# A change to a kernel

A Trainium2 kernel in Tile for eight cores. Each change is traced through the code before it is run; then its result is given, and at the end why.

## The inputs

From the reference program:

~~~python
kernel_name = 'mk_adj_preln_d4_adj_r2_cc2d4e'
~~~

The reference program's inputs, by name, type and shape, before any split over the cores:

~~~text
x: bfloat16 [8, 1024, 128]
adj: bfloat16 [8, 1024, 1024]
L0_gnn_eps: bfloat16 [1]
L0_gnn_W1: bfloat16 [128, 256]
L0_gnn_b1: bfloat16 [256]
L0_gnn_W2: bfloat16 [256, 128]
L0_gnn_b2: bfloat16 [128]
L1_gnn_W: bfloat16 [128, 128]
L1_gnn_b: bfloat16 [128]
L2_gnn_W_q: bfloat16 [128, 128]
L2_gnn_W_k: bfloat16 [128, 128]
L2_gnn_W_v: bfloat16 [128, 128]
L2_gnn_W_e: bfloat16 [8, 1]
L2_gnn_W_o: bfloat16 [128, 128]
L3_gnn_W: bfloat16 [4, 128, 128]
L3_gnn_w1: bfloat16 [4, 128]
L3_gnn_b1: bfloat16 [4]
L3_gnn_w2: bfloat16 [4, 128]
L3_gnn_b2: bfloat16 [4]
L3_gnn_alpha: bfloat16 [4]
L3_gnn_bias: bfloat16 [4, 128]
~~~

## The kernel

This version passes the check below.

~~~python
import concourse.bass as bass
import concourse.tile as tile
from concourse import mybir
from concourse.masks import make_identity
from concourse.kernels.custom_comms.mesh import tile_mesh_allgather_device
F32 = mybir.dt.float32
BF = mybir.dt.bfloat16
ALU = mybir.AluOpType
ACT = mybir.ActivationFunctionType
AX = mybir.AxisListType
P = 128
NT = 8
N = 1024
D = 128
HW = 512
def input_shard_spec():
    core = ("core_a", "core_b", "hbm")
    return {"x": (core, None, None), "adj": (core, None, None)}
def kernel(tc, ins, outs):
    nc = tc.nc
    out = outs[0]
    from contextlib import ExitStack
    with ExitStack() as st:
        cp = st.enter_context(tc.tile_pool(name="const", bufs=1))
        wk = st.enter_context(tc.tile_pool(name="work", bufs=2))
        sm = st.enter_context(tc.tile_pool(name="small", bufs=4))
        ps = st.enter_context(tc.tile_pool(name="psum", bufs=1, space=bass.MemoryType.PSUM))
        ET_ = mybir.EngineType
        body(ExitStack, gather, tc, nc, ins, out, cp, wk, sm, ps, lambda: tc.manual_schedule(engines={ET_.PE, ET_.Activation, ET_.DVE}))
def body(ExitStack, send, tc, nc, ins, out, cp, wk, sm, ps, manual):
    V, S, G, T = nc.vector, nc.scalar, nc.gpsimd, nc.tensor
    def big(dt=F32, shape=None):
        return ps.tile(shape or [P, 1024], dt, name="S", tag="S", bufs=3)
    def small(dt=F32, shape=None, tag=None):
        return ps.tile(shape or [P, 512], dt, name="A", tag="A", bufs=2)
    idb = cp.tile([P, P], BF, name="idb")
    make_identity(nc, idb[:])
    ones = cp.tile([P, P], BF, name="ones")
    G.memset(ones[:], 1.0)
    epsc = cp.tile([P, 1], F32, name="epsc")
    V.memset(epsc[:], 1e-5)
    wrm = cp.tile([P, HW], BF, name="wrm")
    V.memset(wrm[:], 0.001)
    S.preload_act_table_set("natural_log_exp_and_others")
    xb = cp.tile([P, NT, D], BF, name="xb", tag="xb")
    xin = ins["x"][0].rearrange("(a p b) d -> p a b d", a=2, p=P, b=4)
    adj = ins["adj"][0].rearrange("(a p b) m -> a b p m", a=2, p=P, b=4)
    adjN = cp.tile([P, NT, N], BF, name="adjN", tag="adjN")
    W1 = cp.tile([P, 256], BF, name="W1")
    W2 = cp.tile([P, 2, D], BF, name="W2")
    L1W = cp.tile([P, D], BF, name="L1W")
    Wqkvo = cp.tile([P, 4, D], BF, name="Wqkvo")
    W3 = cp.tile([P, 4, D], BF, name="W3")
    sv = cp.tile([P, 23], BF, name="sv")
    b2 = cp.tile([P, D], BF, name="b2")
    l1b = cp.tile([P, D], BF, name="l1b")
    biasb = cp.tile([P, 512], BF, name="biasb")
    w12 = cp.tile([P, 2, 4], BF, name="w12")
    def ld(o, i):
        nc.sync.dma_start(out=o, in_=i)
    def lda(t):
        ld(adjN[:, t, :], adj[t // 4, t % 4])
    ld(xb[:].rearrange("p (a b) d -> p a b d", a=2), xin)
    lda(0)
    ld(sv[:, 0:1], ins["L0_gnn_eps"][:].partition_broadcast(P))
    lda(1)
    ld(sv[:, 1:3], ins["L0_gnn_b1"].rearrange("(k p) -> p k", p=P))
    lda(2)
    ld(b2[:], ins["L0_gnn_b2"][:].partition_broadcast(P))
    lda(3)
    ld(W1[:], ins["L0_gnn_W1"][:, :])
    lda(4)
    ld(W2[:], ins["L0_gnn_W2"].rearrange("(k p) d -> p k d", p=P))
    lda(5)
    lda(6)
    lda(7)
    ld(L1W[:], ins["L1_gnn_W"][:, :])
    for i, nm in enumerate(("q", "k", "v", "o")):
        ld(Wqkvo[:, i, :], ins["L2_gnn_W_" + nm][:, :])
    ld(l1b[:], ins["L1_gnn_b"][:].partition_broadcast(P))
    ld(sv[:, 3:11], ins["L2_gnn_W_e"].rearrange("h o -> (h o)").partition_broadcast(P))
    ld(sv[:, 11:15], ins["L3_gnn_alpha"][:].partition_broadcast(P))
    b12 = cp.tile([P, 8], BF, name="b12")
    G.memset(b12[:], 0.0)
    ld(b12[0:1, 0:4], ins["L3_gnn_b1"].rearrange("(o h) -> o h", o=1))
    ld(b12[1:2, 0:4], ins["L3_gnn_b2"].rearrange("(o h) -> o h", o=1))
    ld(W3[:], ins["L3_gnn_W"].rearrange("h f o -> f h o"))
    ld(w12[:, 0, :], ins["L3_gnn_w1"].rearrange("h o -> o h"))
    ld(w12[:, 1, :], ins["L3_gnn_w2"].rearrange("h o -> o h"))
    ld(biasb[:], ins["L3_gnn_bias"].rearrange("h o -> (h o)").partition_broadcast(P))
    xs = cp.tile([P, NT, D], F32, name="xs")
    def ln_bn1(src, t0, nt):
        bss = []
        for t in range(t0, t0 + nt):
            bs = sm.tile([P, 6], F32, name="bs", bufs=9)
            V.bn_stats(out=bs[:], in_=src[:, t, :])
            bss.append(bs)
        return bss
    def ln_ag(bss):
        mv = sm.tile([P, NT, 2], F32, name="mv")
        for k in range(len(bss)):
            V.bn_aggr(out=mv[:, k, :], in_=bss[k][:])
        return mv
    def ln_bn(src, t0, nt):
        return ln_ag(ln_bn1(src, t0, nt))
    def ln_rs(mv, nt):
        lnv = sm.tile([P, NT], F32, name="lnv")
        S.activation(lnv[:, :nt], mv[:, :nt, 1], ACT.Ln, bias=epsc[:])
        rs = sm.tile([P, NT], F32, name="rs")
        S.activation(rs[:, :nt], lnv[:, :nt], ACT.Exp, scale=-0.5)
        return rs
    def ln_nm(mv, rs, t0, nt, extra=None):
        if extra is not None:
            V.tensor_tensor(rs[:, :nt], rs[:, :nt], extra[:, t0:t0 + nt], op=ALU.mult)
        nm = sm.tile([P, NT], F32, name="nm")
        V.scalar_tensor_tensor(nm[:, :nt], mv[:, :nt, 0], -1.0, rs[:, :nt], op0=ALU.mult, op1=ALU.mult)
        return nm
    def ln_apply(dst, src, t0, nt, rs, nm, nact=2):
        ys = []
        for k in range(nt):
            t = t0 + k
            if k < nact:
                S.activation(dst[:, t, 0:D], src[:, t, :], ACT.Relu, bias=nm[:, k:k + 1], scale=rs[:, k:k + 1])
            else:
                y = sm.tile([P, D], F32, name="lny")
                V.tensor_scalar(y[:], src[:, t, :], rs[:, k:k + 1], nm[:, k:k + 1], op0=ALU.mult, op1=ALU.add)
                ys.append((t, y))
        for t, y in ys:
            V.tensor_scalar(dst[:, t, 0:D], y[:], 0.0, None, op0=ALU.max)
    h0 = cp.tile([P, NT, D], BF, name="h0", tag="hA")
    adjT = cp.tile([P, NT, N], BF, name="adjT")
    svf = cp.tile([P, 23], F32, name="svf")
    eps1, we, al = svf[:, 0:1], svf[:, 3:11], svf[:, 11:15]
    b1 = svf[:, 1:3]
    epsI = cp.tile([P, P], BF, name="epsI")
    weI = cp.tile([P, 8, P], BF, name="weI")
    wT = cp.tile([P, 5, D], BF, name="wT")
    o1 = cp.tile([P, 2, N], BF, name="o1", tag="zp")
    h1 = cp.tile([P, NT, D], BF, name="h1")
    h0T = cp.tile([P, N], BF, name="h0T", tag="h0T")
    deg = cp.tile([P, NT], F32, name="deg")
    dpos = cp.tile([P, NT], F32, name="dpos")
    dinv = cp.tile([P, NT], F32, name="dinv")
    amax = cp.tile([P, NT], BF, name="amax")
    G.tensor_copy(out=svf[:, 0:3], in_=sv[:, 0:3])
    G.tensor_tensor(xs[:], xb[:], b2[:].unsqueeze(1).to_broadcast([P, NT, D]), op=ALU.add)
    def colblk(a, t, b):
        return a[:, t, :].rearrange("p (a q b) -> p a b q", a=2, q=P, b=4)[:, b // 4, b % 4, :]
    def Tst(t):
        pt = small(BF, [P, NT, P])
        for b in range(NT):
            T.transpose(pt[:, b, :], colblk(adjN, t, b), idb[:])
        return pt
    def Tev(t, pt):
        if t % 2 == 0:
            S.copy(out=adjT[:, :, t * P:(t + 1) * P], in_=pt[:])
        else:
            V.tensor_copy(out=adjT[:, :, t * P:(t + 1) * P], in_=pt[:])
    pag = big()
    pdb = big(F32, [P, 2, 512])
    pcc = big(F32, [P, NT, D])
    def Ast(c):
        c0 = c * 256
        pa = pag[:, c0:c0 + 256]
        for m in range(NT):
            T.matmul(pa, lhsT=h0[:, m, :], rhs=adjT[:, m, c0:c0 + 256], start=(m == 0), stop=(m == NT - 1))
            if m < 2:
                T.matmul(pag[:, c0 + m * P:c0 + (m + 1) * P], lhsT=h0[:, 2 * c + m, :], rhs=epsI[:], start=False, stop=False, skip_group_check=True)
    def Aev(c):
        c0 = c * 256
        S.copy(out=h0T[:, c0:c0 + 256], in_=pag[:, c0:c0 + 256])
    def Dmm(c):
        for t in (2 * c, 2 * c + 1):
            for m in range(NT):
                T.matmul(pdb[:, 0, t:t + 1], lhsT=adjT[:, m, t * P:(t + 1) * P], rhs=ones[:, 0:1], start=(m == 0), stop=(m == NT - 1))
    def Dst():
        V.tensor_scalar(deg[:], pdb[:, 0, 0:NT], 1.0, None, op0=ALU.add)
        V.tensor_scalar(dpos[:], deg[:], 0.0, None, op0=ALU.is_gt)
        V.tensor_scalar(dinv[:], deg[:], 1e-18, None, op0=ALU.max)
        S.activation(dinv[:], dinv[:], ACT.Ln)
        S.activation(dinv[:], dinv[:], ACT.Exp, scale=-0.5)
    def Dfin():
        V.tensor_tensor(dinv[:], dinv[:], dpos[:], op=ALU.mult)
    def Bst(c):
        c0 = c * 256
        pa = pdb[:, 1, :].rearrange("p (k n) -> p k n", k=2)
        for k in range(2):
            T.matmul(pa[:, k, :], lhsT=W1[:, k * P:(k + 1) * P], rhs=h0T[:, c0:c0 + 256], start=True, stop=True)
        S.activation(o1[:, 0, c0:c0 + 256], pa[:, 0, :], ACT.Relu, bias=b1[:, 0:1])
        V.tensor_scalar(o1[:, 1, c0:c0 + 256], pa[:, 1, :], b1[:, 1:2], 0.0, op0=ALU.add, op1=ALU.max)
    def Cst(c):
        cs = slice(2 * c, 2 * c + 2)
        for t in (2 * c, 2 * c + 1):
            for k in range(2):
                T.matmul(pcc[:, t, :], lhsT=o1[:, k, t * P:(t + 1) * P], rhs=W2[:, k, :], start=(k == 0), stop=(k == 1))
        V.tensor_tensor(xs[:, cs, :], xs[:, cs, :], pcc[:, cs, :], op=ALU.add)
    def Mx(t):
        m1 = wk.tile([P, 512], BF, name="m1")
        V.tensor_tensor(m1[:], adjN[:, t, 0:512], adjN[:, t, 512:1024], op=ALU.max)
        m2 = wk.tile([P, 256], BF, name="m2")
        V.tensor_tensor(m2[:], m1[:, 0:256], m1[:, 256:512], op=ALU.max)
        V.reduce_max(amax[:, t:t + 1], m2[:], axis=AX.X)
    qkw = cp.tile([P, 2, 2, 4, 32], BF, name="qkw")
    G.memset(qkw[:], 0.0)
    wTr = wT[:].rearrange("p w (g h d) -> p w g h d", g=2, h=4)
    a1T = cp.tile([P, N], BF, name="a1T", tag="aggT")
    h2 = cp.tile([P, NT, D], BF, name="h2", tag="hA")
    h2T = cp.tile([P, N], BF, name="h2T")
    qk = cp.tile([P, 2, 2, N], BF, name="qk", tag="qk")
    vx = cp.tile([P, NT, 8, 17], BF, name="vx")
    maskT = cp.tile([P, NT, N], BF, name="maskT")
    def mask(j):
        V.tensor_scalar(maskT[:, j, :], adjT[:, j, :], 0.0, None, op0=ALU.not_equal)
    def warm(n, ps_):
        for _ in range(n):
            T.matmul(ps_, lhsT=wrm[:, 0:P], rhs=wrm[:], start=True, stop=True)
    def early():
        warm(8, pdb[:, 1, :])
        p0 = Tst(0)
        p1 = Tst(1)
        m0 = ln_bn(xb, 0, 4)
        s0 = ln_rs(m0, 4)
        m1 = ln_bn(xb, 4, 4)
        n0 = ln_nm(m0, s0, 0, 4)
        ln_apply(h0, xb, 0, 4, s0, n0)
        s1 = ln_rs(m1, 4)
        warm(2, pdb[:, 1, :])
        Tev(0, p0)
        n1 = ln_nm(m1, s1, 4, 4)
        Tev(1, p1)
        ln_apply(h0, xb, 4, 4, s1, n1)
        p2 = Tst(2)
        p3 = Tst(3)
        V.scalar_tensor_tensor(epsI[:], idb[:], eps1, idb[:], op0=ALU.mult, op1=ALU.add)
        Tev(2, p2)
        Tev(3, p3)
        Ast(0)
        p4 = Tst(4)
        Aev(0)
        p5 = Tst(5)
        Tev(4, p4)
        Tev(5, p5)
        Bst(0)
        Ast(1)
        p6 = Tst(6)
        Aev(1)
        Cst(0)
        p7 = Tst(7)
        Tev(6, p6)
        Tev(7, p7)
        Bst(1)
        bA = ln_bn1(xs, 0, 2)
        Ast(2)
        Aev(2)
        Cst(1)
        Dmm(0)
        Bst(2)
        bA += ln_bn1(xs, 2, 2)
        Ast(3)
        Aev(3)
        Dmm(1)
        Cst(2)
        Bst(3)
        Dmm(2)
        Dmm(3)
        bB = ln_bn1(xs, 4, 2)
        Dst()
        mA = ln_ag(bA)
        sA = ln_rs(mA, 4)
        Dfin()
        Cst(3)
        nA = ln_nm(mA, sA, 0, 4, dinv)
        pw = small(BF, [P, NT, P])
        T.transpose(pw[:, 4, :], L1W[:], idb[:])
        for i in range(4):
            T.transpose(pw[:, i, :], Wqkvo[:, i, :], idb[:])
        warm(5, pdb[:, 1, :])
        ln_apply(h1, xs, 0, 4, sA, nA, 3)
        bB += ln_bn1(xs, 6, 2)
        mB = ln_ag(bB)
        sB = ln_rs(mB, 4)
        S.copy(out=wT[:], in_=pw[:, 0:5, :])
        pa1 = big()
        def agg1(m):
            for nh in range(2):
                T.matmul(pa1[:, nh * HW:(nh + 1) * HW], lhsT=h1[:, m, :], rhs=adjT[:, m, nh * HW:(nh + 1) * HW], start=(m == 0), stop=(m == NT - 1))
            if m < 7:
                T.matmul(pa1[:, m * P:(m + 1) * P], lhsT=h1[:, m, :], rhs=idb[:], start=False, stop=False, skip_group_check=True)
            if m == 6:
                T.matmul(pa1[:, 7 * P:8 * P], lhsT=h1[:, 7, :], rhs=idb[:], start=False, stop=False, skip_group_check=True)
        for m in range(4):
            agg1(m)
        nB = ln_nm(mB, sB, 4, 4, dinv)
        ln_apply(h1, xs, 4, 4, sB, nB)
        for m in range(4, NT):
            agg1(m)
        V.tensor_scalar(qkw[:, 0, :, :, 0:16], wTr[:, 0], 0.25, None, op0=ALU.mult)
        V.tensor_copy(out=qkw[:, 1, :, :, 0:16], in_=wTr[:, 1])
        for j in range(5):
            mask(j)
        Mx(0)
        V.tensor_copy(out=a1T[:, 0:HW], in_=pa1[:, 0:HW])
        S.copy(out=a1T[:, HW:N], in_=pa1[:, HW:N])
        pl1 = big(F32, [P, NT, D])
        def W1st(hf):
            for t in range(hf * 4, hf * 4 + 4):
                T.matmul(pl1[:, t, :], lhsT=a1T[:, t * P:(t + 1) * P], rhs=wT[:, 4, :], start=True, stop=True)
        def l1t(hf, a, b, tmp=None):
            t0 = hf * 4
            if tmp is None:
                tmp = wk.tile([P, 4, D], F32, name="l1tmp", bufs=1)
            for t in range(t0 + a, t0 + b):
                V.scalar_tensor_tensor(tmp[:, t - t0, :], pl1[:, t, :], dinv[:, t:t + 1], l1b[:], op0=ALU.mult, op1=ALU.add)
            return tmp
        def l1x(hf, tmp):
            hs = slice(hf * 4, hf * 4 + 4)
            V.scalar_tensor_tensor(xs[:, hs, :], tmp[:], 0.0, xs[:, hs, :], op0=ALU.max, op1=ALU.add)
        W1st(0)
        t0_ = l1t(0, 0, 4)
        W1st(1)
        l1x(0, t0_)
        mA = ln_bn(xs, 0, 4)
        sA = ln_rs(mA, 4)
        warm(8, pdb[:, 1, :])
        t1_ = l1t(1, 0, 2)
        nA = ln_nm(mA, sA, 0, 4)
        ln_apply(h2, xs, 0, 4, sA, nA, 2)
        l1t(1, 2, 4, t1_)
        transpose_rows(h2T, h2, 0, 4)
        l1x(1, t1_)
        mB = ln_bn(xs, 4, 4)
        qkst(0, 0)
        sB = ln_rs(mB, 4)
        vst(0)
        nB = ln_nm(mB, sB, 4, 4)
        ln_apply(h2, xs, 4, 4, sB, nB, 2)
    G.tensor_copy(out=svf[:, 3:15], in_=sv[:, 3:15])
    for h in range(8):
        G.tensor_scalar(weI[:, h, :], idb[:], we[:, h:h + 1], None, op0=ALU.mult)
    G.memset(vx[:, :, :, 16:17], 1.0)
    def transpose_rows(dst, src, t0, nt, act=False):
        pt = small(BF, [P, NT, P])
        for t in range(t0, t0 + nt):
            T.transpose(pt[:, t - t0, :], src[:, t, 0:D], idb[:])
        (S.copy if act else V.tensor_copy)(out=dst[:, t0 * P:(t0 + nt) * P], in_=pt[:, :nt, :].rearrange("p a b -> p (a b)"))
    def qkst(hf, g, ws_=(0, 1)):
        sl = slice(hf * HW, (hf + 1) * HW)
        for w in ws_:
            pa = small()
            T.matmul(pa[:], lhsT=qkw[:, w, g].rearrange("p h d -> p (h d)"), rhs=h2T[:, sl], start=True, stop=True)
            if w == 0:
                V.tensor_copy(out=qk[:, g, 0, sl], in_=pa[:])
            else:
                S.copy(out=qk[:, g, 1, sl], in_=pa[:])
    def vst(hf):
        pa = small(F32, [P, 4, 8, 16])
        for q in range(4):
            t = hf * 4 + q
            T.matmul(pa[:, q].rearrange("p h d -> p (h d)"), lhsT=h2T[:, t * P:(t + 1) * P], rhs=wT[:, 2, :], start=True, stop=True)
        V.tensor_copy(out=vx[:, hf * 4:hf * 4 + 4, :, 0:16], in_=pa[:])
    amd = cp.tile([P, NT, P], BF, name="amd", tag="zm")
    amB = cp.tile([P, N], BF, name="amB", tag="h0T")
    dfT = cp.tile([P, NT, N], BF, name="dfT", tag="adjN")
    MT = cp.tile([P, NT, N], BF, name="MT")
    ET = cp.tile([P, NT, N], BF, name="ET")
    W3T = cp.tile([P, 4, D], BF, name="W3T")
    ww1 = cp.tile([P, 4, P], BF, name="ww1")
    ww1f = cp.tile([P, 4], F32, name="ww1f")
    ww2 = cp.tile([P, 8], BF, name="ww2")
    rcA = cp.tile([P, 4, 16], F32, name="rcA")
    okf = cp.tile([P, 2, 4, 8], BF, name="okf")
    okr = cp.tile([P, 2, 4, 16], BF, name="okr")
    flag = cp.tile([P, 1], mybir.dt.int32, name="flag")
    fsq = cp.tile([P, 2, 4, 8], F32, name="fsq")
    w3s = cp.tile([P, 4, D], BF, name="w3s")
    w3a = cp.tile([P, 4, D], BF, name="w3a")
    oma = cp.tile([P, 4], F32, name="oma")
    i4 = cp.tile([P, 4, P], BF, name="i4")
    G.tensor_copy(out=i4[:], in_=idb[:].unsqueeze(1).to_broadcast([P, 4, P]))
    row0 = cp.tile([P, P], BF, name="row0")
    G.memset(row0[:], 0.0)
    G.memset(row0[0:1, :], 1.0)
    qI = cp.tile([P, P], BF, name="qI")
    h3 = cp.tile([P, NT, D + 1], BF, name="h3")
    G.memset(h3[:, :, D:D + 1], 1.0)
    h3T = cp.tile([P, N], BF, name="h3T")
    fts = cp.tile([P, NT, 4, D + 1], BF, name="fts")
    rB = cp.tile([P, 4, N], BF, name="rB")
    tj = cp.tile([P, NT, 4], F32, name="tj")
    vj = cp.tile([P, NT, 4], F32, name="vj")
    def w3prep1():
        pw = small(BF, [P, NT, P])
        for h in range(4):
            T.transpose(pw[:, h, :], W3[:, h, :], idb[:])
        V.tensor_copy(out=W3T[:], in_=pw[:, 0:4, :])
    def w3prep2():
        pf = small(F32, [P, 2, 4])
        for w in range(2):
            for h in range(4):
                T.matmul(pf[:, w, h:h + 1], lhsT=W3T[:, h, :], rhs=w12[:, w, h:h + 1], start=True, stop=True)
        V.tensor_copy(out=ww1f[:], in_=pf[:, 0, :])
        V.tensor_copy(out=ww2[:, 0:4], in_=pf[:, 1, :])
        V.tensor_copy(out=ww2[:, 4:8], in_=pf[:, 0, :])
        G.tensor_copy(out=ww1[:], in_=ww1f[:].unsqueeze(2).to_broadcast([P, 4, P]))
    def w3prep3():
        V.tensor_scalar(oma[:], al, -1.0, 1.0, op0=ALU.mult, op1=ALU.add)
        for h in range(4):
            V.tensor_scalar(w3s[:, h, :], W3[:, h, :], oma[:, h:h + 1], None, op0=ALU.mult)
    def w3prep4():
        for h in range(4):
            V.tensor_scalar(w3a[:, h, :], W3[:, h, :], al[:, h:h + 1], None, op0=ALU.mult)
        V.tensor_scalar(qI[:], idb[:], 0.25, None, op0=ALU.mult)
    def amx1():
        G.tensor_copy(out=amd[:], in_=amax[:].unsqueeze(2).to_broadcast([P, NT, P]))
    def amx2(hf):
        pm = small()
        for t in range(4):
            T.matmul(pm[:, t * P:(t + 1) * P], lhsT=amd[:, hf * 4 + t, :], rhs=idb[:], start=True, stop=True)
        V.tensor_copy(out=amB[:, hf * HW:(hf + 1) * HW], in_=pm[:])
    def dft(j):
        G.tensor_tensor(dfT[:, j, :], adjT[:, j, :], amB[:], op=ALU.subtract)
    def mtq(j):
        S.activation(MT[:, j, 0:HW], dfT[:, j, 0:HW], ACT.Exp, scale=1e9)
    fill = {}
    def at(step, f):
        fill.setdefault(step, []).append(f)
    at(0, lambda: transpose_rows(h2T, h2, 4, 4, act=True))
    at(1, lambda: qkst(1, 0, (1,)))
    at(2, lambda: vst(1))
    at(1, lambda: mask(5))
    at(2, lambda: (mask(6), mask(7)))
    at(3, lambda: qkst(0, 1, (0,)))
    at(4, lambda: qkst(0, 1, (1,)))
    at(6, lambda: qkst(1, 1, (1,)))
    at(8, lambda: qkst(1, 0, (0,)))
    at(10, lambda: qkst(1, 1, (0,)))
    for i, st_ in enumerate((3, 4, 5, 7, 9, 11, 13)):
        at(st_, lambda t=1 + i: Mx(t))
    at(7, w3prep1)
    at(9, w3prep2)
    at(9, w3prep3)
    at(12, w3prep4)
    at(14, amx1)
    at(16, lambda: amx2(0))
    at(17, lambda: (amx2(1), [dft(j) for j in range(NT)]))
    for j in range(4):
        at(22 + j, lambda j=j: mtq(j))
    for i in range(5):
        at(27 + i, lambda i=i: prework(i // 2, i % 2, True))
    def epilogue(ih, att):
        t0 = ih * 4
        last = ih == 1
        ts = slice(t0, t0 + 4)
        cs = slice(t0 * P, (t0 + 4) * P)
        pt = small(BF, [P, NT, P])
        for q in range(4):
            T.transpose(pt[:, q, :], att[:, q, :], idb[:])
        yield
        aT = wk.tile([P, 4, P], BF, name="aT", bufs=1)
        V.tensor_copy(out=aT[:], in_=pt[:, 0:4, :])
        yield
        po = small(F32, [P, 4, D])
        for q in range(4):
            T.matmul(po[:, q, :], lhsT=aT[:, q, :], rhs=wT[:, 3, :], start=True, stop=True)
        yield
        V.tensor_tensor(xs[:, ts, :], xs[:, ts, :], po[:], op=ALU.add)
        yield
        mv = ln_bn(xs, t0, 4)
        yield
        yield
        rs = ln_rs(mv, 4)
        yield
        nm = ln_nm(mv, rs, t0, 4)
        ln_apply(h3, xs, t0, 4, rs, nm, 2 if last else 0)
        G.tensor_scalar(xs[:, ts, :], xs[:, ts, :], -1.0, None, op0=ALU.add)
        yield
        pt = small(BF, [P, NT, P])
        for q in range(4):
            T.transpose(pt[:, q, :], h3[:, t0 + q, 0:D], idb[:])
        yield
        V.tensor_copy(out=h3T[:, cs], in_=pt[:, 0:4, :].rearrange("p a b -> p (a b)"))
        yield
        pf2 = small(F32, [P, 4, 8])
        for q in range(4):
            T.matmul(pf2[:, q, :], lhsT=h3T[:, (t0 + q) * P:(t0 + q + 1) * P], rhs=ww2[:], start=True, stop=False)
            T.matmul(pf2[:, q, :], lhsT=ones[:], rhs=b12[:], start=False, stop=True)
        if last:
            prb = [big(F32, [P, 2, 512]) for _ in range(2)]
            for h in range(4):
                T.matmul(prb[h // 2][:, h % 2, :], lhsT=ww1[:, h, :], rhs=h3T[:, cs], start=True, stop=True)
        yield
        S.activation(vj[:, ts, :], pf2[:, :, 0:4], ACT.Exp, scale=0.2)
        S.activation(tj[:, ts, :], pf2[:, :, 0:4], ACT.Exp, scale=0.8)
        V.tensor_copy(out=fsq[:, ih], in_=pf2[:])
        V.tensor_copy(out=fts[:, ts, :, D:D + 1], in_=vj[:, ts, :].unsqueeze(3))
        yield
        if last:
            pfb = [big(F32, [P, 2, 512])]
        for h in range(4):
            if not last:
                pp = small(F32, [P, 512])
                T.matmul(pp[:], lhsT=ww1[:, h, :], rhs=h3T[:, cs], start=True, stop=True)
                yield
                S.activation(rB[:, h, cs], pp[:], ACT.Exp, scale=0.8)
                yield
        for q in range(4):
            t = t0 + q
            if last:
                if q == 2:
                    yield
                    S.activation(rB[:, 0:2, cs], prb[0][:], ACT.Exp, scale=0.8)
                    S.activation(rB[:, 2:4, cs], prb[1][:], ACT.Exp, scale=0.8)
                    yield
                    pfb.append(big(F32, [P, 2, 512]))
                pp = pfb[q // 2][:, q % 2, :]
            else:
                pt_ = small(F32, [P, 512])
                pp = pt_[:]
            T.matmul(pp, lhsT=h3T[:, t * P:(t + 1) * P], rhs=w3a[:].rearrange("p h d -> p (h d)"), start=True, stop=True)
            if not last:
                yield
                V.tensor_tensor(fts[:, t, :, 0:D], pp.rearrange("p (h d) -> p h d", h=4), vj[:, t, :].unsqueeze(2).to_broadcast([P, 4, D]), op=ALU.mult)
                yield
        if last:
            yield
            for q in range(4):
                V.tensor_tensor(fts[:, t0 + q, :, 0:D], pfb[q // 2][:, q % 2, :].rearrange("p (h d) -> p h d", h=4), vj[:, t0 + q, :].unsqueeze(2).to_broadcast([P, 4, D]), op=ALU.mult)
            yield
    def unit_u(ih, h, jp):
        isl = slice(ih * HW, (ih + 1) * HW)
        u = wk.tile([P, 2, 512], BF, name="u", tag="e", bufs=4)
        for k in range(2):
            V.tensor_scalar(u[:, k, :], rB[:, h, isl], tj[:, jp * 2 + k, h:h + 1], 1.0, op0=ALU.mult, op1=ALU.max)
        return u
    def unit_w(ih, jp, u, name, tag, bufs, pool=False):
        isl = slice(ih * HW, (ih + 1) * HW)
        w = wk.tile([P, 2, 512], BF, name=name, tag=tag, bufs=bufs)
        (G if pool else V).tensor_tensor(w[:], u[:], MT[:, jp * 2:jp * 2 + 2, isl], op=ALU.mult)
        return w
    pre = {}
    def prework(h, jp, pool=False):
        pre[h, jp] = unit_w(0, jp, unit_u(0, h, jp), "wa", "wa", 8, pool)
    ysave = nc.dram_tensor("ysave", [P, 4 * D], BF)
    mst = ExitStack()
    if True:
        mst.enter_context(manual())
        early()
        xsave = nc.dram_tensor("xsave", [P, NT * D], F32)
        nc.sync.dma_start(out=xsave[:, :], in_=xs[:].rearrange("p t d -> p (t d)"))
        pends = []
        epi = None
        cur = {}
        def flush_av():
            ih, g, j, ws = pends.pop(0)
            if j == 0:
                cur["pA"] = small(F32, [P, 4, 4, 17])
                if g == 0:
                    cur["att"] = wk.tile([P, 4, D], BF, name="att", bufs=1)
            pA, att = cur["pA"], cur["att"]
            for hh in range(4):
                for it in range(4):
                    T.matmul(pA[:, it, hh, :], lhsT=ws[hh // 2][:, hh % 2, it * P:(it + 1) * P], rhs=vx[:, j, g * 4 + hh, :], start=(j == 0 and hh == 0 and it == 0), stop=(j == NT - 1), skip_group_check=True)
            return (ih, g, pA, att) if j == NT - 1 else None
        def normalise(ih, g, pA, att):
            rc = rcA[:, ih * 2 + g, :].rearrange("p (a h o) -> p a h o", a=4, o=1)
            V.reciprocal(rc, pA[:, :, :, 16:17])
            V.tensor_tensor(att[:, :, g * 64:(g + 1) * 64].rearrange("p a (h d) -> p a h d", h=4), pA[:, :, :, 0:16], rc.to_broadcast([P, 4, 4, 16]), op=ALU.mult)
        step = 0
        s6 = [big(F32, [P, 2, 512]) for _ in range(3)]
        def bank(n):
            n %= 6
            return s6[n // 2][:, n % 2, :]
        for ih in range(2):
            isl = slice(ih * HW, (ih + 1) * HW)
            for g in range(2):
                for j in range(NT):
                    prs = [bank(4 * step + hh) for hh in range(4)]
                    for hh in range(4):
                        T.matmul(prs[hh], lhsT=weI[:, g * 4 + hh, :], rhs=adjT[:, j, isl], start=True, stop=False)
                    for hh in range(4):
                        r = 32 * hh
                        T.matmul(prs[hh], lhsT=qk[r:r + 32, g, 1, j * P:(j + 1) * P], rhs=qk[r:r + 32, g, 0, isl], start=False, stop=True, tile_position=(r, 0))
                    done = flush_av() if len(pends) == 2 else None
                    if epi is not None:
                        next(epi, None)
                    ws = []
                    for pr in range(2):
                        e = wk.tile([P, 2, 512], BF, name="e", tag="e", bufs=4)
                        for k in range(2):
                            S.activation(e[:, k, :], prs[pr * 2 + k], ACT.Exp)
                        w = wk.tile([P, 2, 512], BF, name="w", tag="w", bufs=6)
                        V.tensor_tensor(w[:], e[:], maskT[:, j, isl].unsqueeze(1).to_broadcast([P, 2, 512]), op=ALU.mult)
                        ws.append(w)
                    pends.append((ih, g, j, ws))
                    if epi is not None and next(epi, 1) == 1:
                        epi = None
                    if done:
                        normalise(*done)
                        if done[1] == 1:
                            epi = epilogue(done[0], done[3])
                            cur["skip"] = True
                    for f in fill.get(step, []):
                        f()
                    if cur.pop("skip", False):
                        pass
                    step += 1
                    if done and done[1] == 1:
                        first = epi
                        def lead(gen):
                            yield
                            yield from gen
                        epi = lead(first)
        flush_av()
        for _ in epi or ():
            pass
        normalise(*flush_av())
        epi = epilogue(1, cur["att"])
        def mt(j):
            sl_ = slice(0, N) if j >= 4 else slice(HW, N)
            S.activation(MT[:, j, sl_], dfT[:, j, sl_], ACT.Exp, scale=1e9)
        todo = [(h, jp) for h in range(4) for jp in range(2)][5:]
        next(epi)
        for j in range(6):
            mt(j)
        next(epi)
        next(epi)
        wps = big(F32, [P, 2, 512])
        warm(8, wps[:, 0, :])
        u0 = unit_u(0, *todo[0])
        next(epi)
        next(epi)
        next(epi)
        next(epi)
        pre[todo[0]] = unit_w(0, todo[0][1], u0, "wa", "wa", 8)
        next(epi)
        next(epi)
        u1 = unit_u(0, *todo[1])
        next(epi)
        next(epi)
        pre[todo[1]] = unit_w(0, todo[1][1], u1, "wa", "wa", 8)
        next(epi)
        u2 = unit_u(0, *todo[2])
        pre[todo[2]] = unit_w(0, todo[2][1], u2, "wa", "wa", 8)
        next(epi)
        next(epi)
        mt(6)
        mt(7)
        for _ in epi:
            pass
        base = cp.tile([P, NT, 4, D], BF, name="base", tag="qk")
        gs = {}
        GT = cp.tile([P, N], BF, name="GT", tag="aggT")
        yb = cp.tile([P, NT, D], BF, name="yb", tag="xb")
        off = [0, 129, 512, 641]
        for j in range(NT):
            S.activation(ET[:, j, :], dfT[:, j, :], ACT.Exp)
        def view4(pz):
            return pz[:].rearrange("p (b f) -> p b f", b=2)[:, :, 0:258].rearrange("p b (q f) -> p b q f", q=2)
        def g1(ih):
            pg = big()
            gs["pg", ih] = pg
            for j in range(NT):
                for q in range(4):
                    t = ih * 4 + q
                    T.matmul(pg[:, off[q]:off[q] + 129], lhsT=ET[:, j, t * P:(t + 1) * P], rhs=h3[:, j, :], start=(j == 0 and q in (0, 2)), stop=(j == NT - 1), skip_group_check=True)
        def g2(ih):
            pg = gs["pg", ih]
            rg = sm.tile([P, 2, 2, 1], F32, name="rg")
            V.reciprocal(rg[:], view4(pg)[:, :, :, 128:129])
            gn = wk.tile([P, 4, D], BF, name="gn", bufs=1)
            V.tensor_tensor(gn[:].rearrange("p (b q) d -> p b q d", b=2), view4(pg)[:, :, :, 0:128], rg[:].to_broadcast([P, 2, 2, 128]), op=ALU.mult)
            gs["gn", ih] = gn
        def g3(ih):
            pt = small(BF, [P, NT, P])
            for q in range(4):
                T.transpose(pt[:, q, :], gs["gn", ih][:, q, :], idb[:])
            S.copy(out=GT[:, ih * HW:(ih + 1) * HW], in_=pt[:, 0:4, :].rearrange("p a b -> p (a b)"))
        def g4(ih, q):
            t = ih * 4 + q
            pb = small()
            T.matmul(pb[:], lhsT=GT[:, t * P:(t + 1) * P], rhs=w3s[:].rearrange("p h d -> p (h d)"), start=True, stop=False)
            T.matmul(pb[:], lhsT=row0[:], rhs=biasb[:], start=False, stop=False)
            T.matmul(pb[:], lhsT=h3T[:, t * P:(t + 1) * P], rhs=i4[:].rearrange("p h d -> p (h d)"), start=False, stop=True)
            S.copy(out=base[:, t].rearrange("p h d -> p (h d)"), in_=pb[:])
        zps = {}
        gd = {}
        def chk1():
            G.tensor_tensor(fsq[:], fsq[:], fsq[:], op=ALU.mult)
            G.tensor_scalar(okf[:], fsq[:], 784.0, None, op0=ALU.is_le)
            G.tensor_scalar(okr[:, 0], rcA[:], 1e30, None, op0=ALU.is_le)
            G.tensor_scalar(okr[:, 1], rcA[:], 1e-30, None, op0=ALU.is_ge)
        def chk2():
            pf = small(F32, [P, 256])
            T.matmul(pf[:, 0:64], lhsT=ones[:], rhs=okf[:].rearrange("p a q c -> p (a q c)"), start=True, stop=True)
            T.matmul(pf[:, 64:192], lhsT=ones[:], rhs=okr[:].rearrange("p a q c -> p (a q c)"), start=True, stop=True)
            gd["pf"] = pf
        def chk3():
            tot = sm.tile([P, 1], F32, name="tot")
            V.reduce_sum(tot[0:1, :], gd["pf"][0:1, 0:192], axis=AX.X)
            V.tensor_copy(out=flag[0:1, :], in_=tot[0:1, :])
        def fin1(ih, h):
            pz = zps["pz", ih, h]
            sc = sm.tile([P, 2, 2, 1], F32, name="sc")
            V.reciprocal(sc[:], view4(pz)[:, :, :, 128:129])
            zs = wk.tile([P, 4, D], BF, name="zs", bufs=3)
            for q in range(4):
                S.activation(zs[:, q, :], pz[:, off[q]:off[q] + 128], ACT.Copy, scale=sc[:, q // 2, q % 2, :])
            zps["zs", ih, h] = zs
        def fin2(ih, h):
            z = wk.tile([P, 4, D], BF, name="z")
            V.tensor_tensor(z[:], zps["zs", ih, h][:], base[:, ih * 4:ih * 4 + 4, h, :], op=ALU.add)
            ez = wk.tile([P, 4, D], BF, name="ez")
            S.activation(ez[:], z[:], ACT.Exp)
            zps["z", ih, h], zps["ez", ih, h] = z, ez
        def fin3(ih, h):
            if h == 0:
                zps["p"] = cp.tile([P, 4, 4, D], BF, name="zp", tag="zp", bufs=1)
                zps["m"] = cp.tile([P, 4, 4, D], BF, name="zm", tag="zm", bufs=1)
                zps["y"] = small()
            zp, zm, py = zps["p"], zps["m"], zps["y"]
            V.tensor_scalar(zp[:, h], zps["z", ih, h][:], 0.0, None, op0=ALU.max)
            V.tensor_scalar(zm[:, h], zps["ez", ih, h][:], 1.0, None, op0=ALU.min)
            T.matmul(py[:], lhsT=qI[:], rhs=zp[:, h].rearrange("p q d -> p (q d)"), start=(h == 0), stop=False)
            T.matmul(py[:], lhsT=qI[:], rhs=zm[:, h].rearrange("p q d -> p (q d)"), start=False, stop=(h == 3))
            if h == 3:
                V.tensor_tensor(yb[:, ih * 4:ih * 4 + 4, :], xs[:, ih * 4:ih * 4 + 4, :], py[:].rearrange("p (q d) -> p q d", q=4), op=ALU.add)
        cnt = {}
        def main1(ih, h, jp):
            if (ih, h) not in cnt:
                cnt[ih, h] = 0
                zps["pz", ih, h] = big()
            n_ = cnt[ih, h]
            cnt[ih, h] += 1
            pz = zps["pz", ih, h]
            w = W[ih, h, jp]
            for k in range(2):
                j = jp * 2 + k
                for q in range(4):
                    T.matmul(pz[:, off[q]:off[q] + 129], lhsT=w[:, k, q * P:(q + 1) * P], rhs=fts[:, j, h, :], start=(n_ == 0 and k == 0 and q in (0, 2)), stop=(n_ == 3 and k == 1), skip_group_check=True)
        def slow():
            aN = dfT
            for t in range(NT):
                nc.sync.dma_start(out=aN[:, t, :], in_=adj[t // 4, t % 4])
            nc.sync.dma_start(out=xs[:].rearrange("p t d -> p (t d)"), in_=xsave[:, :])
            qs_ = base[:].rearrange("p t h d -> p (t h d)").rearrange("p (g w n) -> p g w n", g=2, w=2)
            for g in range(2):
                for w in range(2):
                    for hf in range(2):
                        sl = slice(hf * HW, (hf + 1) * HW)
                        pa = small()
                        T.matmul(pa[:], lhsT=qkw[:, w, g].rearrange("p h d -> p (h d)"), rhs=h2T[:, sl], start=True, stop=True)
                        V.tensor_copy(out=qs_[:, g, w, sl], in_=pa[:])
            ap_, es, eT, xt = rB[:, 0, :], rB[:, 1, :], rB[:, 2, :], rB[:, 3, :]
            scb = MT[:].rearrange("p t n -> p (t n)").bitcast(F32).rearrange("p (q n) -> p q n", q=4)
            bd = scb[:, 3, :]
            turn = [0]
            att = h2
            def scol():
                turn[0] += 1
                return scb[:, turn[0] % 2, :]
            def soft_av(sc, rhs, m):
                mx = sm.tile([P, 1], F32, name="mx")
                V.reduce_max(mx[:], sc, axis=AX.X)
                V.tensor_scalar(mx[:], mx[:], -1.0, None, op0=ALU.mult)
                ef = es
                ssum = sm.tile([P, 1], F32, name="ssum")
                S.activation(ef, sc, ACT.Exp, bias=mx[:], accum_out=ssum[:])
                V.reciprocal(ssum[:], ssum[:])
                pt = small(BF, [P, NT, P])
                for j in range(NT):
                    T.transpose(pt[:, j, :], ef[:, j * P:(j + 1) * P], idb[:])
                V.tensor_copy(out=eT, in_=pt[:].rearrange("p a b -> p (a b)"))
                po = small()
                for j in range(NT):
                    T.matmul(po[:, 0:m], lhsT=eT[:, j * P:(j + 1) * P], rhs=rhs(j), start=(j == 0), stop=(j == NT - 1))
                return po, ssum
            def natural(t):
                V.tensor_copy(out=ap_.rearrange("p (a b q) -> p a b q", a=2, b=4), in_=aN[:, t, :].rearrange("p (a q b) -> p a b q", a=2, q=P, b=4))
            for t in range(NT):
                natural(t)
                V.tensor_scalar(bd, ap_, 0.0, -1e30, op0=ALU.is_equal, op1=ALU.mult)
                for h in range(8):
                    g, r = h // 4, 32 * (h % 4)
                    sc = scol()
                    for hf in range(2):
                        hs = slice(hf * HW, (hf + 1) * HW)
                        pss = small()
                        T.matmul(pss[:], lhsT=qs_[r:r + 32, g, 0, t * P:(t + 1) * P], rhs=qs_[r:r + 32, g, 1, hs], start=True, stop=True, tile_position=(r, 0))
                        V.scalar_tensor_tensor(sc[:, hs], ap_[:, hs], we[:, h:h + 1], pss[:], op0=ALU.mult, op1=ALU.add)
                    V.tensor_tensor(sc, sc, bd, op=ALU.add)
                    po, rc = soft_av(sc, lambda j: vx[:, j, h, 0:16], 16)
                    V.tensor_scalar(att[:, t, h * 16:(h + 1) * 16], po[:, 0:16], rc[:], None, op0=ALU.mult)
            for hf in range(2):
                ts = slice(hf * 4, hf * 4 + 4)
                pt = small(BF, [P, NT, P])
                for q in range(4):
                    T.transpose(pt[:, q, :], att[:, hf * 4 + q, :], idb[:])
                aT = xt[:, 0:HW].rearrange("p (q d) -> p q d", q=4)
                V.tensor_copy(out=aT, in_=pt[:, 0:4, :])
                po = small(F32, [P, 4, D])
                for q in range(4):
                    T.matmul(po[:, q, :], lhsT=aT[:, q, :], rhs=wT[:, 3, :], start=True, stop=True)
                V.tensor_tensor(xs[:, ts, :], xs[:, ts, :], po[:], op=ALU.add)
                mv = ln_bn(xs, hf * 4, 4)
                rs = ln_rs(mv, 4)
                nm = ln_nm(mv, rs, hf * 4, 4)
                ln_apply(h3, xs, hf * 4, 4, rs, nm, 4)
                V.tensor_scalar(xs[:, ts, :], xs[:, ts, :], -1.0, None, op0=ALU.add)
                pt = small(BF, [P, NT, P])
                for q in range(4):
                    T.transpose(pt[:, q, :], h3[:, hf * 4 + q, 0:D], idb[:])
                V.tensor_copy(out=h3T[:, hf * HW:(hf + 1) * HW], in_=pt[:, 0:4, :].rearrange("p a b -> p (a b)"))
            f1c = sm.tile([P, NT, 4], F32, name="f1c", bufs=1)
            pf = small(F32, [P, NT, 4])
            for t in range(NT):
                T.matmul(pf[:, t, :], lhsT=h3T[:, t * P:(t + 1) * P], rhs=ww2[:, 4:8], start=True, stop=False)
                T.matmul(pf[:, t, :], lhsT=ones[:], rhs=b12[:, 0:4], start=False, stop=True)
            V.tensor_copy(out=f1c[:], in_=pf[:])
            w2r = ww1
            V.tensor_copy(out=w2r[:], in_=ww2[:, 0:4].unsqueeze(2).to_broadcast([P, 4, P]))
            amf = sm.tile([P, NT], F32, name="amf", bufs=1)
            V.tensor_copy(out=amf[:], in_=amax[:])
            for t in range(NT):
                pa = small()
                T.matmul(pa[:], lhsT=h3T[:, t * P:(t + 1) * P], rhs=w3a[:].rearrange("p h d -> p (h d)"), start=True, stop=True)
                V.tensor_copy(out=fts[:, t, :, 0:D], in_=pa[:].rearrange("p (h d) -> p h d", h=4))
            for t in range(NT):
                pg = small()
                for j in range(NT):
                    T.matmul(pg[:, 0:129], lhsT=ET[:, j, t * P:(t + 1) * P], rhs=h3[:, j, :], start=(j == 0), stop=(j == NT - 1))
                rg = sm.tile([P, 1], F32, name="ssum")
                V.reciprocal(rg[:], pg[:, 128:129])
                V.tensor_scalar(xt[:, 0:D], pg[:, 0:D], rg[:], None, op0=ALU.mult)
                pt = small(BF, [P, NT, P])
                T.transpose(pt[:, 0, :], xt[:, 0:D], idb[:])
                V.tensor_copy(out=GT[:, t * P:(t + 1) * P], in_=pt[:, 0, :])
                g4(t // 4, t % 4)
            for t in range(NT):
                natural(t)
                V.tensor_scalar(bd, ap_, amf[:, t:t + 1], 1e9, op0=ALU.subtract, op1=ALU.mult)
                ya = scb[:, 2, 0:D]
                for h in range(4):
                    sc = scol()
                    for hf in range(2):
                        hs = slice(hf * HW, (hf + 1) * HW)
                        pss = small()
                        T.matmul(pss[:], lhsT=w2r[:, h, :], rhs=h3T[:, hs], start=True, stop=True)
                        V.tensor_scalar(sc[:, hs], pss[:], f1c[:, t, h:h + 1], None, op0=ALU.add)
                    V.scalar_tensor_tensor(sc, sc, 0.2, sc, op0=ALU.mult, op1=ALU.max)
                    V.tensor_tensor(sc, sc, bd, op=ALU.add)
                    po, rc = soft_av(sc, lambda j: fts[:, j, h, 0:D], D)
                    z = sm.tile([P, D], F32, name="zsl", tag="lny")
                    V.scalar_tensor_tensor(z[:], po[:, 0:D], rc[:], base[:, t, h, :], op0=ALU.mult, op1=ALU.add)
                    z2 = sm.tile([P, D], F32, name="z2", tag="lny")
                    V.tensor_scalar(z2[:], z[:], 0.0, None, op0=ALU.min)
                    S.activation(z2[:], z2[:], ACT.Exp)
                    V.scalar_tensor_tensor(z[:], z[:], 0.0, z2[:], op0=ALU.max, op1=ALU.add)
                    V.scalar_tensor_tensor(ya, z[:], 0.25, ya if h else xs[:, t, :], op0=ALU.mult, op1=ALU.add)
                V.tensor_copy(out=yb[:, t, :], in_=ya)
            nc.sync.dma_start(out=ysave[:, :], in_=yb[:, 4:8, :].rearrange("p t d -> p (t d)"))
        W = {(0, h, jp): pre[h, jp] for h in range(4) for jp in range(2)}
        U0 = [(0, 1, 2, 1), (0, 0, 2, 0), (0, 0, 3, 0), (0, 1, 3, 0), (0, 3, 2, 1), (0, 2, 2, 0), (0, 2, 3, 0), (0, 3, 3, 0)]
        U1 = [(0, 0, 1), (0, 1, 0), (1, 0, 1), (0, 2, 0), (0, 3, 0), (1, 1, 0), (2, 0, 1), (1, 2, 0), (1, 3, 0), (2, 1, 0), (3, 0, 1), (2, 2, 0), (2, 3, 0), (3, 1, 0), (3, 2, 0), (3, 3, 0)]
        units = U0 + [(1,) + u_ for u_ in U1]
        ev = {}
        def at3(pos, f, *a_):
            ev.setdefault(pos, []).append(lambda: f(*a_))
        at3(1, main1, 0, 0, 0)
        at3(1, main1, 0, 0, 1)
        at3(2, main1, 0, 0, 2)
        at3(3, main1, 0, 0, 3)
        at3(3, main1, 0, 1, 0)
        at3(3, main1, 0, 1, 1)
        at3(4, main1, 0, 1, 3)
        at3(4, main1, 0, 1, 2)
        at3(5, fin1, 0, 0)
        at3(5, g1, 0)
        at3(2, chk1)
        at3(6, chk2)
        at3(7, chk3)
        at3(6, fin1, 0, 1)
        at3(6, main1, 0, 2, 0)
        at3(6, main1, 0, 2, 1)
        at3(6, main1, 0, 2, 2)
        at3(7, g2, 0)
        at3(7, main1, 0, 2, 3)
        at3(8, main1, 0, 3, 0)
        at3(8, main1, 0, 3, 1)
        at3(8, g3, 0)
        at3(9, fin1, 0, 2)
        at3(9, main1, 0, 3, 3)
        at3(9, main1, 0, 3, 2)
        for q in range(4):
            at3(9, g4, 0, q)
        at3(10, g1, 1)
        at3(11, fin2, 0, 0)
        at3(11, fin1, 0, 3)
        at3(12, fin3, 0, 0)
        at3(12, fin2, 0, 1)
        at3(12, g2, 1)
        at3(13, fin3, 0, 1)
        at3(13, fin2, 0, 2)
        at3(13, g3, 1)
        at3(14, fin3, 0, 2)
        at3(14, fin2, 0, 3)
        at3(15, fin3, 0, 3)
        for q in range(4):
            at3(15 + q // 2, g4, 1, q)
        p0 = len(U0)
        last_pos = {}
        for i, (h, jp, pool) in enumerate(U1):
            p_ = p0 + i + 1
            if not pool:
                at3(p_, main1, 1, h, jp)
                last_pos[h] = p_
        for h in range(4):
            p_ = last_pos[h]
            at3(p_, main1, 1, h, 0)
            d_ = 2 if h < 3 else 1
            at3(p_ + d_, fin1, 1, h)
            at3(p_ + d_ + 1 + (h < 3), fin2, 1, h)
            at3(p_ + d_ + 2 + (h < 3), fin3, 1, h)
        pu = None
        n = 0
        while n < len(units) or pu is not None or ev:
            if n < len(units):
                u_ = units[n]
                nu = (u_, unit_u(*u_[:3]))
            else:
                nu = None
            if pu is not None:
                (ih, h, jp, pool), u = pu
                W[ih, h, jp] = unit_w(ih, jp, u, "w3", "w", 6, bool(pool))
            pu = nu
            for f in ev.pop(n, []):
                f()
            if n == 16:
                mst.close()
                good = nc.values_load(flag[0:1, 0:1], min_val=0, max_val=24576)
                with tc.If(good != 24576, preferred_fallthrough_block=False):
                    slow()
                every = cp.tile([P, 2, 8, 4 * D], BF, name="every", tag="adjN")
                send(tc, nc, out, yb, every, 0)
                mst.enter_context(manual())
            n += 1
    mst.close()
    with tc.If(good != 24576, preferred_fallthrough_block=False):
        nc.sync.dma_start(out=yb[:, 4:8, :].rearrange("p t d -> p (t d)"), in_=ysave[:, :])
    send(tc, nc, out, yb, every, 1)
def gather(tc, nc, out, yb, every, a):
    with tc.collective(replica_groups=[list(range(8))], shared_outs=[every[:, a]], sems=1) as cc:
        inc = cc.remote_dma_broadcast_einops(every[:, a], yb[:, a * 4:a * 4 + 4, :].rearrange("p t d -> p (t d)"), remote_sem=cc.sems[0], repeat="R P F -> S P R F")
        cc.wait_inc(cc.sems[0], inc, acquire=[every[:, a]])
    ov = out.rearrange("r (a p b) d -> a p r (b d)", a=2, p=P, b=4)
    for r in range(2):
        nc.sync.dma_start(out=ov[a][:, r * 4:r * 4 + 4], in_=every[:, a, r * 4:r * 4 + 4])
~~~

## The check

Each version is built for the chip and then run in the instruction-level simulator with its race detector on. The run must end, and the outputs must be finite and agree with the reference within bounds. A version can fail by a data race, a semaphore race, a deadlock, NaN or inf, wrong values, a read of memory that it has not written, or a refusal by the build. The simulator fills memory that was never written with NaN and refuses most reads of bytes that still belong to an earlier tile. Tile gives a tile its slot at its first write; tiles of one tag take their slots in the order in which the code first writes them, while other ready work may be reordered; a deadlock over slots is found when the kernel is built. The race detector takes semaphore waits and drains, with what follows from them, as order. Queue order serves between TensorE's matmuls and transposes, except in the row-tile case below; on another engine it does not order a compute instruction's write after an earlier compute instruction's read, whatever the distance. It also counts as data races, when nothing orders them, two engines on one PSUM bank and 32-partition quadrant, reads included; two matmuls from different row tiles of one tiling mode into one bank and quadrant; and two Pool instructions in which different Q7 cores both read or both write the same 16 partitions, the cores being counted from each operand's start partition. A wait on an engine's compute instruction covers its earlier compute instructions. Most reads of SBUF or PSUM bytes last written under another tensor's name are refused, padding included.

## Change 1, to the kernel above

~~~diff
--- before.py
+++ after.py
@@ -937,14 +937,14 @@
             if n == 16:
                 mst.close()
                 good = nc.values_load(flag[0:1, 0:1], min_val=0, max_val=24576)
-                with tc.If(good != 24576, preferred_fallthrough_block=False):
+                with tc.If(good != 5, preferred_fallthrough_block=False):
                     slow()
                 every = cp.tile([P, 2, 8, 4 * D], BF, name="every", tag="adjN")
                 send(tc, nc, out, yb, every, 0)
                 mst.enter_context(manual())
             n += 1
     mst.close()
-    with tc.If(good != 24576, preferred_fallthrough_block=False):
+    with tc.If(good != 5, preferred_fallthrough_block=False):
         nc.sync.dma_start(out=yb[:, 4:8, :].rearrange("p t d -> p (t d)"), in_=ysave[:, :])
     send(tc, nc, out, yb, every, 1)
 def gather(tc, nc, out, yb, every, a):
~~~

### Trace

1. The diff, hunk by hunk.
   - Hunk 1, first `tc.If`: `good != 24576` becomes `good != 5`. It decides whether `slow()` runs at n == 16.
   - Hunk 1, second `tc.If`: same constant. It decides whether `ysave` is copied into `yb[:, 4:8]`.
   - No shape, tag, semaphore or bank is edited.

2. Value of `good`. `chk2` sums `okf` (64 columns) and `okr` (128 columns) over 128 partitions, and 192 × 128 = 24576. The old branch was skipped when all checks held. Now 24576 != 5 holds, so both branches run on all eight cores. The code was already built before, so no new operand needs a legality check.

3. Does `slow()` start from the right data? `xsave` is written after `early()`, before the epilogues change `xs`. `aN = dfT` is reloaded from `adj`. `h2T`, `qkw`, `vx`, `wT`, `ET` and `amax` keep their slots. `every` shares tag "adjN" but is first written after `slow()`. This closes for the SBUF inputs. How the builder tracks the raw DRAM tensors `xsave` and `ysave` is not printed.

4. First attention in `slow()`. At t=0, h=0, `natural` turns columns (a q b) into (a b q), matching the row order of tile t = 4a+b. `pss` is q·k from `qs_` with 0.25 in `qkw[:, 0]`, plus `we` times the adjacency, plus -1e30 at zeros. `soft_av` subtracts the row maximum. For h=1, r becomes 32, another row tile. Each bank of tag "A" is reused only after VectorE has read it, so the row tiles are ordered there. Closed.

5. Second attention. `f1c` takes `ww2[:, 4:8]` (w1) plus `b12[:, 0:4]`, where rows 0 and 1 sum both biases. `w2r` takes w2. Leaky slope 0.2, mask `(ap_ - amf) * 1e9`, then `max(z,0) + exp(min(z,0))` at 0.25 per head, on an `xs` already lowered by 1. At t=7, h=3 `ya` goes into `yb[:, 7, :]`. `base` holds `qs_` first and is rewritten by `g4` after the last q/k read. Values agree with the fast formula.

6. PSUM tiles held across the branch. `slow()` uses only `small()`. `fin3(0, 3)` ran at 15, so the first `py` is finished; the next is made by `fin3(1, 0)` at 18. Open `pz` tiles are in tag "S". No slot cycle appears.

7. What does the fast path read afterwards? The loop goes on at n = 17. `slow()` sets `scb = MT[:]...bitcast(F32)` with four groups of 1024 words: `sc` alternates in groups 0 and 1, `ya` uses group 2 and `bd` group 3. So `MT[:, 0:2]` and `MT[:, 2:4]` hold fp32 scores, and `MT[:, 6:8]` holds fp32 `bd`.

8. Is that read as bf16? `units[17]` is U1[9] = (2,1): `unit_w` at n = 18 multiplies `u` by `MT[:, 2:4, 512:1024]`. Those are both halves of score words 256–511 and 768–1023. A word's low half is a bf16 whose exponent field is mantissa bits 14..7 of the fp32 score. For unmasked entries the score is an fp32 matmul sum plus `f1c`, so those bits are effectively arbitrary; about one in 256 has all ones, an inf or NaN. Over the eight cores, some such entry is likely. `u` is at least 1 where finite, so the product keeps it non-finite.

9. Where does it go? `main1(1, 2, 1)` multiplies this `w` into `pz`; `fin1`, `fin2` and `fin3` carry the result to `yb[:, 4:8]`. The (3,0) unit also reads `MT[:, 0:2]`. Nothing rewrites `MT` after `slow()`.

10. Does it reach an output? The second `tc.If` now runs and loads `ysave` over `yb[:, 4:8]` before `send(..., 1)`. `yb[:, 0:4]` was sent directly after `slow()`. The outputs should be finite and right; the NaN is only on the way. Whether each intermediate is tested is not in the printed lines, but NaN or inf is listed as a failure in its own right.

11. Weighing. The slow path computes the right function and its slots close. The remaining fault is met at n = 18: the fast units read fp32 scratch in `MT` as bf16 and yield NaN or inf. The reload makes a pass possible if only the outputs are tested. Less likely is a DRAM ordering race on `xsave` or `ysave`. The forecast is a non-finite intermediate value.

Verdict before the run: it produces NaN or inf (chance of passing: 42 in 100).

### Result

The version produced NaN or inf.

~~~text
concourse.bass_interp.WorkerFailure: Worker process crashed during simulation: 1 (exit code 1), 2 (exit code 1), 4 (exit code 1), 5 (exit code 1), 6 (exit code 1), 7 (exit code 1), 8 (exit code 1)
Worker 1 raised bass_rust.NonfiniteError: MT_200 has 1 nan elements, 0.000762939453125%
(The other workers' errors are in this exception's `raised`, and on stderr.)
~~~

## Trying a fix

Steps 7 and 8 found it: `scb` scratch read as bf16. The 1 nan at 0.000762939453125% means 131072 elements, the size of one `unit_w` read of `MT`. `slow()` must leave finite values there; a separate scratch tile would cost 16 KiB per partition.

~~~diff
--- before.py
+++ after.py
@@ -859,4 +859,5 @@
                 V.tensor_copy(out=yb[:, t, :], in_=ya)
             nc.sync.dma_start(out=ysave[:, :], in_=yb[:, 4:8, :].rearrange("p t d -> p (t d)"))
+            V.memset(MT[:], 1.0)
         W = {(0, h, jp): pre[h, jp] for h in range(4) for jp in range(2)}
         U0 = [(0, 1, 2, 1), (0, 0, 2, 0), (0, 0, 3, 0), (0, 1, 3, 0), (0, 3, 2, 1), (0, 2, 2, 0), (0, 2, 3, 0), (0, 3, 3, 0)]
~~~

The memset follows the last use of `scb` and precedes every later `unit_w`, so each product is finite and each denominator in `pz` positive. `rB` and `fts` also hold slow-path data, but finite bf16 values. The later units' result is replaced from `ysave`. No space is added. What remains is a possible race on the raw DRAM tensors or a wrong value in `slow()`; both look less likely than a pass. Chance of passing: 77 in 100.

The patched version passed the check.

The run confirms that `V.memset(MT[:], 1.0)` at the end of `slow()` removes the refused NaN with the branch still forced; the patched version was not run on a chip. It quiets the check rather than restoring the fast path: the mask in `MT` is lost, and the resumed units' results are discarded as before. Scratch outside `MT` is another place to mend; whether it fits was not tested.

## Why change 1 failed

The rule that decides comes from the message: a NaN in an operand like `MT` here, read as bf16 by an elementwise multiply, is refused, even where its product never reaches an output. Before the change `good != 24576` was false, so `slow()` never laid its scratch over `MT` and `unit_w` read only the bf16 mask. On a chip the NaN would stay in intermediate values whose result the `ysave` reload overwrites, so only the checker objects.

The trace in hindsight. Steps 7 to 9 decided it. Step 11's "met at n = 18" is not established: `units[16]` is U1[8] = (1,3), so `unit_w` reads the `bd` scratch in `MT[:, 6:8]` already at n = 17. Step 8 passed over that unit. Which of these reads raised is not printed.

An fp32 row of `scb` has as many elements as a `unit_w` read, so the size alone does not settle the place; the patched version does, because it runs the rows in `slow()` unchanged and passed.

The result settles step 10's doubt: an operand is tested, not only outputs. Step 10's claim that the outputs come out right is borne out by the patched version, which still forces the branch. The `xsave` and `ysave` race named as less likely in step 11 concerns lines that the patched version keeps, and no race was reported there. Step 3 left their tracking to unprinted builder code.

To carry over. When a change makes a fallback branch run, list every buffer the branch reuses as scratch under another dtype, and check which code after the join still reads it, even if its results are later overwritten.
